# Weight-load and constant-load overlap, and reordered mix, gate, key-value and zero-fill work in the attention block

A Trainium2 kernel in raw Bass, reviewed for correctness before it was run.

## The reference

~~~python
import numpy as np
import jax
import jax.numpy as jnp
def _softmax(x, axis=-1):
    return jax.nn.softmax(x, axis=axis)
def _gelu(x):
    return jax.nn.gelu(x, approximate=True)
def _silu(x):
    return jax.nn.silu(x)
def _sigmoid(x):
    return jax.nn.sigmoid(x)
def _layernorm(x, axis=-1, eps=1e-05):
    m = jnp.mean(x, axis=axis, keepdims=True)
    v = jnp.var(x, axis=axis, keepdims=True)
    return (x - m) / jnp.sqrt(v + eps)
def _scatter_add(tgt, idx, src, axis=0):
    return tgt.at[idx].add(src)
def _segment_sum(src, seg, n):
    return jax.ops.segment_sum(src, seg, n)
kernel_name = 'mk_seq_preln_d1_jaxref_r4_c3c013'
def setup_inputs(seed: int=0):
    np.random.seed(seed)
    _w = jnp.asarray
    def _L0_attn_setup():
        import jax, jax.numpy as jnp
        import numpy as np
        B, T, C = (4, 512, 512)
        H = 32
        N = C // H
        N_LAYER = 12
        LAYER_ID = 6
        EPS = 1e-05 * 144
        key = jax.random.key(seed)
        ks = jax.random.split(key, 8)
        r01 = LAYER_ID / N_LAYER
        r1a0 = 1.0 - LAYER_ID / N_LAYER
        ddd = jnp.arange(C, dtype=jnp.float32) / C
        time_maa_k = (ddd ** r1a0).reshape(1, 1, C)
        time_maa_v = time_maa_k + 0.3 * r01
        time_maa_r = (ddd ** (0.5 * r1a0)).reshape(1, 1, C)
        time_maa_g = time_maa_r
        h = jnp.arange(H, dtype=jnp.float32) / (H - 1)
        time_decay = (-6.0 + 5.0 * h ** (0.7 + 0.3 * r01)).reshape(H, 1)
        zigzag = (((jnp.arange(H) + 1) % 3).astype(jnp.float32) - 1.0) * 0.1
        time_faaaa = (r01 * (1.0 - h) + zigzag).reshape(H, 1)
        def W(k):
            return jax.random.normal(k, (C, C), dtype=jnp.float32) * 0.02
        return {'x': jax.random.normal(ks[0], (B, T, C), dtype=jnp.float32), 'time_maa_k': time_maa_k, 'time_maa_v': time_maa_v, 'time_maa_r': time_maa_r, 'time_maa_g': time_maa_g, 'time_decay': time_decay, 'time_faaaa': time_faaaa, 'Wr': W(ks[1]), 'Wk': W(ks[2]), 'Wv': W(ks[3]), 'Wg': W(ks[4]), 'Wo': W(ks[5]), 'gamma': jnp.ones((C,), jnp.float32), 'beta': jnp.zeros((C,), jnp.float32)}
    _L0_attn_in = _L0_attn_setup()
    def _L0_ffn_setup():
        import jax, jax.numpy as jnp
        import numpy as np
        key = jax.random.key(seed)
        k1, k2, k3, k4, k5 = jax.random.split(key, 5)
        B, L, H, N = (2, 512, 512, 2048)
        x = jax.random.normal(k1, (B, L, H), dtype=jnp.float32)
        W0 = jax.random.normal(k2, (N, H), dtype=jnp.float32) * (1.0 / np.sqrt(H))
        bias0 = jax.random.normal(k3, (N,), dtype=jnp.float32) * 0.02
        W1 = jax.random.normal(k4, (H, N), dtype=jnp.float32) * (1.0 / np.sqrt(N))
        bias1 = jax.random.normal(k5, (H,), dtype=jnp.float32) * 0.02
        return {'x': x, 'W0': W0, 'bias0': bias0, 'W1': W1, 'bias1': bias1}
    _L0_ffn_in = _L0_ffn_setup()
    _d = {'L0_attn_x': _L0_attn_in['x'], 'L0_attn_time_maa_k': _L0_attn_in['time_maa_k'], 'L0_attn_time_maa_v': _L0_attn_in['time_maa_v'], 'L0_attn_time_maa_r': _L0_attn_in['time_maa_r'], 'L0_attn_time_maa_g': _L0_attn_in['time_maa_g'], 'L0_attn_time_decay': _L0_attn_in['time_decay'], 'L0_attn_time_faaaa': _L0_attn_in['time_faaaa'], 'L0_attn_Wr': _L0_attn_in['Wr'], 'L0_attn_Wk': _L0_attn_in['Wk'], 'L0_attn_Wv': _L0_attn_in['Wv'], 'L0_attn_Wg': _L0_attn_in['Wg'], 'L0_attn_Wo': _L0_attn_in['Wo'], 'L0_attn_gamma': _L0_attn_in['gamma'], 'L0_attn_beta': _L0_attn_in['beta'], 'L0_ffn_W0': _L0_ffn_in['W0'], 'L0_ffn_bias0': _L0_ffn_in['bias0'], 'L0_ffn_W1': _L0_ffn_in['W1'], 'L0_ffn_bias1': _L0_ffn_in['bias1']}
    _x0 = _d['L0_attn_x']
    _d['L0_attn_x'] = jax.random.normal(jax.random.fold_in(jax.random.key(seed), 1), (4, 2048, 512), dtype=_x0.dtype)
    del _x0
    return _d
def reference(L0_attn_x, L0_attn_time_maa_k, L0_attn_time_maa_v, L0_attn_time_maa_r, L0_attn_time_maa_g, L0_attn_time_decay, L0_attn_time_faaaa, L0_attn_Wr, L0_attn_Wk, L0_attn_Wv, L0_attn_Wg, L0_attn_Wo, L0_attn_gamma, L0_attn_beta, L0_ffn_W0, L0_ffn_bias0, L0_ffn_W1, L0_ffn_bias1):
    def _L0_attn_ref(x, time_maa_k, time_maa_v, time_maa_r, time_maa_g, time_decay, time_faaaa, Wr, Wk, Wv, Wg, Wo, gamma, beta):
        import jax, jax.numpy as jnp
        import numpy as np
        B, T, C = (4, 512, 512)
        H = 32
        N = C // H
        N_LAYER = 12
        LAYER_ID = 6
        EPS = 1e-05 * 144
        B, T, C = x.shape
        Hh = time_decay.shape[0]
        Nn = C // Hh
        Q = 64 if T % 64 == 0 else 128 if T % 128 == 0 else T
        nC = T // Q
        xx = jnp.pad(x, ((0, 0), (1, 0), (0, 0)))[:, :T] - x
        xk = x + xx * time_maa_k
        xv = x + xx * time_maa_v
        xr = x + xx * time_maa_r
        xg = x + xx * time_maa_g
        r = (xr @ Wr.T).reshape(B, T, Hh, Nn).transpose(0, 2, 1, 3)
        k = (xk @ Wk.T).reshape(B, T, Hh, Nn).transpose(0, 2, 3, 1)
        v = (xv @ Wv.T).reshape(B, T, Hh, Nn).transpose(0, 2, 1, 3)
        g = jax.nn.silu(xg @ Wg.T)
        w = jnp.exp(-jnp.exp(time_decay))
        u = time_faaaa
        ws = (w ** Q).reshape(1, Hh, 1, 1)
        qa = jnp.arange(Q)
        wk = (w ** (Q - 1 - qa)[None, :]).reshape(1, Hh, 1, Q)
        wb = (w ** qa[None, :]).reshape(1, Hh, Q, 1)
        i = qa[:, None]
        j = qa[None, :]
        pw = w.reshape(Hh, 1, 1) ** jnp.maximum(i - j - 1, 0)[None]
        w_mat = jnp.where(i > j, pw, jnp.where(i == j, u.reshape(Hh, 1, 1), jnp.zeros((), x.dtype))).reshape(1, Hh, Q, Q)
        rr = r.reshape(B, Hh, nC, Q, Nn).transpose(2, 0, 1, 3, 4)
        kk = k.reshape(B, Hh, Nn, nC, Q).transpose(3, 0, 1, 2, 4)
        vv = v.reshape(B, Hh, nC, Q, Nn).transpose(2, 0, 1, 3, 4)
        def step(state, inp):
            rc, kc, vc = inp
            att = rc @ kc * w_mat
            yc = att @ vc + rc @ state * wb
            new_state = ws * state + kc * wk @ vc
            return (new_state, yc)
        state0 = jnp.zeros((B, Hh, Nn, Nn), x.dtype)
        _, ys = jax.lax.scan(step, state0, (rr, kk, vv))
        y = ys.transpose(1, 0, 3, 2, 4).reshape(B, T, Hh, Nn)
        mu = jnp.mean(y, axis=-1, keepdims=True)
        var = jnp.mean(jnp.square(y - mu), axis=-1, keepdims=True)
        yn = ((y - mu) / jnp.sqrt(var + EPS)).reshape(B, T, C) * gamma + beta
        out = yn * g @ Wo.T
        return out
    def _L0_ffn_ref(x, W0, bias0, W1, bias1):
        import jax, jax.numpy as jnp
        import numpy as np
        B, L, H = x.shape
        X = x.reshape(-1, H).astype(jnp.float16)
        D = jnp.dot(X.astype(jnp.float32), W0.T) + bias0
        D = jax.nn.gelu(D, approximate=False).astype(jnp.float16)
        E = jnp.dot(D.astype(jnp.float32), W1.T) + bias1
        return E.astype(jnp.float16).reshape(B, L, H)
    x = L0_attn_x
    x = x + _L0_attn_ref(_layernorm(x, axis=-1), L0_attn_time_maa_k, L0_attn_time_maa_v, L0_attn_time_maa_r, L0_attn_time_maa_g, L0_attn_time_decay, L0_attn_time_faaaa, L0_attn_Wr, L0_attn_Wk, L0_attn_Wv, L0_attn_Wg, L0_attn_Wo, L0_attn_gamma, L0_attn_beta)
    x = x + _L0_ffn_ref(_layernorm(x, axis=-1), L0_ffn_W0, L0_ffn_bias0, L0_ffn_W1, L0_ffn_bias1)
    return x
_drawn_inputs = setup_inputs
def setup_inputs(seed=0):
    import zlib
    import numpy as np
    out = dict(_drawn_inputs(seed))
    spreads = {'L0_attn_gamma': (1.0, 0.6), 'L0_attn_beta': (0.0, 0.8)}
    factors = {'L0_attn_time_faaaa': 8.0, 'L0_ffn_bias0': 4.946, 'L0_ffn_bias1': 3.532}
    for name, (base, spread) in spreads.items():
        noise = np.random.default_rng([zlib.crc32(name.encode()), seed]).standard_normal(out[name].shape)
        drawn = base * np.exp(spread * noise) if base else spread * noise
        out[name] = jnp.asarray(drawn.astype(out[name].dtype))
    for name, factor in factors.items():
        out[name] = (out[name] * factor).astype(out[name].dtype)
    return out
~~~

## The kernel before

This version passed the check below.

Parts that the change does not touch are left out, as marked.

~~~python
from contextlib import ExitStack
import numpy as np
import concourse.bass as bass
from concourse import mybir
F32, F16, I32 = mybir.dt.float32, mybir.dt.float16, mybir.dt.int32
ALU = mybir.AluOpType
ACT = mybir.ActivationFunctionType
AX = mybir.AxisListType
P = 128
C = 512
H, N = 32, 16
G = C // P
HID = 2048
Q = 64
BT, NT = 256, 2
NCH = BT // Q
T = 2048
FT, FN = 512, 4
LN_EPS = 1e-5
GN_EPS = 1e-5 * 144
KS = 2.0 ** 10
ATT_S = 2.0 ** -5
STATE_S = 2.0 ** -7
YG_S = 2.0 ** -1
EXP_BITS = 0x7F800000
RSQRT_MAGIC = 0x5F3759DF
class Step:
    def __init__(self, nc, ctx, name, per, unit=1, passed=None):
        self.sem = ctx.enter_context(nc.semaphore(name))
# ... lines 30 to 33 left out
    def wait(self, eng, block, k=None):
        value = (block * self.per + (self.per if k is None else k)) * self.unit
        if not isinstance(value, int) or value > 0:
            eng.wait_ge(self.sem, value)
    def wait_apart(self, eng, block, k=None):
        self.wait(eng, block, k)
        if not isinstance(block, int):
            eng.sem_inc(self.passed, 1)
def rsqrt(eng, step, block, x, y, t, first):
    half = dict(scalar=-0.5, in1=x, op0=ALU.mult, op1=ALU.mult)
    newton = [lambda: eng.tensor_tensor(t, y, y, ALU.mult),
              lambda: eng.scalar_tensor_tensor(out=t, in0=t, **half),
              lambda: eng.scalar_tensor_tensor(out=y, in0=t, scalar=1.5, in1=y, op0=ALU.add, op1=ALU.mult)]
    guess = [lambda: eng.tensor_scalar(t.bitcast(I32), x.bitcast(I32), 1, None, ALU.logical_shift_right),
             lambda: eng.tensor_scalar(y.bitcast(I32), t.bitcast(I32), -1.0, float(RSQRT_MAGIC), ALU.mult, ALU.add)]
    for k, instruction in enumerate(guess + 3 * newton):
        step.done(instruction())
        yield
        step.wait(eng, block, first + k + 1)
def in_turn(*parts):
    parts = list(parts)
    while parts:
        parts = [part for part in parts if next(part, parts) is None]
RSQRT_STEPS = 11
def load_weights(nc, ctx, tag, units, rho, scl, centre, ident16, centring):
    nu, nw = len(units), rho.shape[1]
    with ExitStack() as own:
        raw = own.enter_context(nc.sbuf_tensor(f"{tag}raw", [P, nu, G, C], F32))
        nat = own.enter_context(nc.sbuf_tensor(f"{tag}nat", [P, 2, 2, G, C], F16))
        junk = own.enter_context(nc.sbuf_tensor(f"{tag}junk", [P, G * C], F32))
        sums = own.enter_context(nc.sbuf_tensor(f"{tag}sums", [P, nu, G], F32))
        most = own.enter_context(nc.sbuf_tensor(f"{tag}most", [P, nw], F32))
        tps = own.enter_context(nc.psum_tensor(f"{tag}tps", [P, 4, 2 * C], F16))
        cps = own.enter_context(nc.psum_tensor(f"{tag}cps", [P, 4, C], F32))
        landed = [Step(nc, own, f"{tag}landed{u}", 1, 16) for u in range(nu)]
        s_cen = Step(nc, own, f"{tag}cen", 1)
        s_cent = Step(nc, own, f"{tag}cent", 1)
        s_sum = Step(nc, own, f"{tag}sum", 1)
        s_max = Step(nc, own, f"{tag}max", 1)
        s_all = Step(nc, own, f"{tag}all", 1)
        s_norm = Step(nc, own, f"{tag}norm", 1)
        s_scl = Step(nc, own, f"{tag}scl", 1)
        s_hi = Step(nc, own, f"{tag}hi", 1)
        s_lo = Step(nc, own, f"{tag}lo", 1)
        s_tr = Step(nc, own, f"{tag}tr", 4)
        s_evd = Step(nc, own, f"{tag}evd", 2)
        s_eva = Step(nc, own, f"{tag}eva", 2)
        cols = [c for _, c, _ in units]
        def evacuate(eng, u, hl, step):
            dst = units[u][2]
            for half in range(2):
                s_tr.wait(eng, u, 2 * hl + half + 1)
                out, src = dst[:, hl, 2 * half:2 * half + 2, :], tps[:, 2 * hl + half, :].rearrange(
                    "p (k c) -> p k c", k=2)
                step.done(eng.activation(out, src, ACT.Copy) if hl else eng.tensor_copy(out, src))
        with nc.Block() as block:
            @block.sync
            def _(eng):
                for u, (src, _, _) in enumerate(units):
                    landed[u].done(eng.dma_start(raw[:, u, :, :], src.rearrange("(b p) c -> p b c", p=P)))
            @block.scalar
            def _(eng):
                for u in range(nu):
                    landed[u].wait(eng, 0)
                    if u == centre:
                        s_cent.wait(eng, 0)
                    for b in range(G):
                        k = u * G + b
                        s_sum.wait(eng, k - 1)
                        s_sum.done(eng.activation(junk[:, 0:C], raw[:, u, b, :], ACT.Square,
                                                  accum_out=sums[:, u, b:b + 1]))
                s_all.wait(eng, 0)
                s_norm.done(eng.activation(rho, most[:, :], ACT.Sqrt))
                for u in range(nu):
                    s_scl.wait(eng, 3)
                    s_tr.wait(eng, u - 2)
                    s_hi.done(eng.activation(nat[:, u % 2, 0, :, :], raw[:, u, :, :], ACT.Identity,
                                             scale=scl[:, cols[u]:cols[u] + 1]))
                    if u:
                        evacuate(eng, u - 1, 1, s_eva)
                evacuate(eng, nu - 1, 1, s_eva)
            @block.gpsimd
            def _(eng):
                s_max.wait(eng, nw - 1)
                s_all.done(eng.partition_all_reduce(most[:, :], most[:, :], P, bass.bass_isa.ReduceOp.max))
            @block.vector
            def _(eng):
                if centre is not None:
                    s_cen.wait(eng, 0)
                    s_cent.done(eng.tensor_copy(raw[:, centre, :, :], cps[:, :, :]))
                for w in range(nw):
                    us = [u for u in range(nu) if cols[u] == w]
                    s_sum.wait(eng, us[-1] * G + G - 1)
                    s_max.done(eng.tensor_reduce(most[:, w:w + 1], sums[:, us[0]:us[-1] + 1, :], AX.XY, ALU.max))
                s_norm.wait(eng, 0)
                s_scl.done(eng.tensor_scalar(rho, rho, 1e-12, None, ALU.max))
                s_scl.wait(eng, 0)
                s_scl.done(eng.tensor_scalar(rho.bitcast(I32), rho.bitcast(I32), EXP_BITS, None, ALU.bitwise_and))
                s_scl.wait(eng, 1)
                s_scl.done(eng.reciprocal(scl, rho))
                s_scl.wait(eng, 2)
                s_scl.done(eng.tensor_scalar(scl, scl, KS, None, ALU.mult))
                for u in range(nu):
                    s_scl.wait(eng, 3)
                    s_hi.wait(eng, u)
                    s_lo.done(eng.scalar_tensor_tensor(
                        out=nat[:, u % 2, 1, :, :].rearrange("p b c -> p (b c)"),
                        in0=raw[:, u, :, :].rearrange("p b c -> p (b c)"),
                        scalar=scl[:, cols[u]:cols[u] + 1],
                        in1=nat[:, u % 2, 0, :, :].rearrange("p b c -> p (b c)"),
                        op0=ALU.mult, op1=ALU.subtract))
                    if u:
                        evacuate(eng, u - 1, 0, s_evd)
                evacuate(eng, nu - 1, 0, s_evd)
            @block.tensor
            def _(eng):
                if centre is not None:
                    landed[centre].wait(eng, 0)
                    for b in range(G):
                        mm = eng.matmul(cps[:, b, :], centring, raw[:, centre, b, :], start=True, stop=True)
                    s_cen.done(mm)
                for u in range(nu):
                    for hl in range(2):
                        (s_lo if hl else s_hi).wait(eng, u)
                        for half in range(2):
                            (s_eva if hl else s_evd).wait(eng, u - 1, half + 1)
                            for kk in range(2):
                                for b in range(G):
                                    k = 2 * half + kk
                                    tr = eng.transpose(tps[:, 2 * hl + half, kk * C + b * P:kk * C + (b + 1) * P],
                                                       nat[:, u % 2, hl, b, k * P:(k + 1) * P], ident16)
                            s_tr.done(tr)
def attention(nc, ctx, x, x1_out, maas, weights, decay, bonus, gamma, beta, consts, nb):
    def sb(name, shape, dt=F32):
        return ctx.enter_context(nc.sbuf_tensor(name, shape, dt))
    def ps(name, shape, dt=F32):
        return ctx.enter_context(nc.psum_tensor(name, shape, dt))
    s_passed = ctx.enter_context(nc.semaphore("a_passed"))
    def step(name, per, unit=1):
        return Step(nc, ctx, name, per, unit, s_passed)
    ident = sb("ident", [P, P])
    ident16 = sb("ident16", [P, P], F16)
    centring = sb("centring", [P, P])
    WT = sb("WT", [P, 5, 2, G, C], F16)
    rho = sb("rho", [P, 5])
    scl = sb("scl", [P, 5])
    maa = sb("maa", [P, 4, G])
    wmask = sb("wmask", [P, NT * 8, Q])
    headmask = sb("headmask", [P, P])
    wb = sb("wb", [P, H])
    wk = sb("wk", [P, H])
    ws = sb("ws", [P, G])
    wsf = sb("wsf", [P, G])
    flag = sb("flag", [P, nb + 1])
    gam = sb("gam", [P, G])
    bet = sb("bet", [P, G])
    gn_eps = sb("gn_eps", [P, 1])
    half_rho_g = sb("half_rho_g", [P, 1])
    out_scale = sb("out_scale", [P, 1])
    s_const = step("s_const", 1, 16)
    with nc.Block() as block:
        @block.sync
        def _(eng):
            s_const.done(eng.dma_start(ident[:, :], consts["ident"]))
            s_const.done(eng.dma_start(ident16[:, :], consts["ident16"]))
            s_const.done(eng.dma_start(centring[:, :], consts["centring"]))
            s_const.done(eng.dma_start(headmask[:, :], consts["headmask"]))
            s_const.wait(eng, 3)
    K_, R_, V_, G_, O_ = range(5)
    load_weights(nc, ctx, "a", [(weights[w], w, WT[:, w, :, :, :]) for w in range(5)],
                 rho[:, :], scl[:, :], V_, ident16[:, :], centring[:, :])
    with ExitStack() as own:
        def tb(name, shape):
            return own.enter_context(nc.sbuf_tensor(name, shape, F32))
        dist = tb("dist", [P, Q])
        after = tb("after", [P, Q])
        same = tb("same", [P, Q])
        ages = tb("ages", [P, 2])
        ep = tb("ep", [P, NT * 8])
        up = tb("up", [P, NT * 8])
        un = tb("un", [P, H])
        en = tb("en", [P, H])
        ec = tb("ec", [P, G])
        diag = tb("diag", [P, NT * 8, Q])
        s_in = Step(nc, own, "t_in", 1, 16)
        s_e = Step(nc, own, "t_e", 1)
        s_n = Step(nc, own, "t_n", 1)
        s_x = Step(nc, own, "t_x", 1)
        s_t = Step(nc, own, "t_t", 1)
        nin = 0
        with nc.Block() as block:
            loads = [(dist[:, :], consts["dist"]), (after[:, :], consts["after"]), (same[:, :], consts["same"]),
                     (ages[:, :], consts["ages"]),
                     (en[:, :], decay.rearrange("h o -> (h o)").partition_broadcast(P)),
                     (un[:, :], bonus.rearrange("h o -> (h o)").partition_broadcast(P))]
            for h in range(8):
                loads.append((ec[N * h:N * h + N, :],
                              decay.rearrange("(g h) o -> h (g o)", h=8)[h].partition_broadcast(N)))
            for m, v in enumerate(maas):
                loads.append((maa[:, m, :], v.rearrange("a b (g p) -> p (a b g)", p=P)))
            loads += [(gam[:, :], gamma.rearrange("(g p) -> p g", p=P)), (bet[:, :], beta.rearrange("(g p) -> p g", p=P))]
            nin = len(loads)
            @block.sync
            def _(eng):
                for dst, src in loads:
                    s_in.done(eng.dma_start(dst, src, allow_slow_non_contiguous=True))
            @block.scalar
            def _(eng):
                s_in.wait(eng, nin - 1)
                for t in (en, ec):
                    s_e.done(eng.activation(t[:, :], t[:, :], ACT.Exp))
                s_n.wait(eng, 5)
                for q in range(NT * 8):
                    s_x.done(eng.activation(wmask[:, q, :], dist[:, :], ACT.Exp, scale=ep[:, q:q + 1]))
                s_x.done(eng.activation(wb[:, :], wb[:, :], ACT.Exp))
                s_x.done(eng.activation(wk[:, :], wk[:, :], ACT.Exp))
                s_x.done(eng.activation(ws[:, :], ec[:, :], ACT.Exp, scale=-float(Q)))
            @block.vector
            def _(eng):
                nq = NT * 8
                s_in.wait(eng, nin - 1)
                s_e.wait(eng, 1)
                s_n.done(eng.tensor_scalar(wb[:, :], en[:, :], ages[:, 0:1], None, ALU.mult))
                s_n.done(eng.tensor_scalar(wk[:, :], en[:, :], ages[:, 1:2], None, ALU.mult))
                for p in range(2):
                    half = slice(Q * p, Q * p + Q)
                    s_n.done(eng.tensor_scalar(ep[half, :], en[half, p:H:2], -1.0, None, ALU.mult))
                    s_n.done(eng.tensor_copy(up[half, :], un[half, p:H:2]))
                s_n.wait(eng, 5)
                s_n.done(eng.tensor_tensor(diag[:, :, :], same[:, :].unsqueeze(1).to_broadcast([P, nq, Q]),
                                           up[:, :].unsqueeze(2).to_broadcast([P, nq, Q]), ALU.mult))
                s_x.wait(eng, nq + 2)
                s_t.done(eng.tensor_tensor(wmask[:, :, :], wmask[:, :, :],
                                           after[:, :].unsqueeze(1).to_broadcast([P, nq, Q]), ALU.mult))
                s_t.wait(eng, 0)
                s_n.wait(eng, 6)
                s_t.done(eng.tensor_tensor(wmask[:, :, :], wmask[:, :, :], diag[:, :, :], ALU.add))
                s_t.done(eng.tensor_scalar(wb[:, :], wb[:, :], ATT_S / STATE_S, None, ALU.mult))
                s_t.done(eng.tensor_scalar(wk[:, :], wk[:, :], STATE_S / KS, None, ALU.mult))
                s_t.done(eng.tensor_scalar(gam[:, :], gam[:, :], YG_S / (2 * KS), None, ALU.mult))
                s_t.done(eng.tensor_scalar(bet[:, :], bet[:, :], YG_S / (2 * KS), None, ALU.mult))
                s_t.done(eng.memset(flag[:, :], 1.0))
                s_t.wait(eng, 6)
                s_t.done(eng.memset(flag[:, 0:nb + 1:T // BT], 0.0))
                s_t.done(eng.tensor_tensor(gn_eps[:, :], rho[:, K_:K_ + 1], rho[:, R_:R_ + 1], ALU.mult))
                s_t.wait(eng, 8)
                s_t.done(eng.tensor_tensor(gn_eps[:, :], gn_eps[:, :], rho[:, V_:V_ + 1], ALU.mult))
                s_t.wait(eng, 9)
                s_t.done(eng.reciprocal(gn_eps[:, :], gn_eps[:, :]))
# ... lines 283 to 285 left out
                s_t.done(eng.tensor_scalar(gn_eps[:, :], gn_eps[:, :], GN_EPS * ATT_S ** 2, None, ALU.mult))
                s_t.done(eng.tensor_scalar(half_rho_g[:, :], rho[:, G_:G_ + 1], 0.5 / KS, None, ALU.mult))
                s_t.done(eng.tensor_tensor(out_scale[:, :], rho[:, G_:G_ + 1], rho[:, O_:O_ + 1], ALU.mult))
                s_t.wait(eng, 14)
                s_t.done(eng.tensor_scalar(out_scale[:, :], out_scale[:, :], 1.0 / (KS * YG_S), None, ALU.mult))
# ... lines 291 to 299 left out
    rT = sb("rT", [P, 2, G, BT], F16)
    kx = sb("kx", [P, 2 * G, NCH, 2, Q], F16)
    rx = sb("rx", [P, 2, G, 4, BT], F16)
    kN = sb("kN", [P, NT, 2, C], F16)
# ... lines 304 to 312 left out
    S = sb("S", [P, C])
# ... lines 314 to 324 left out
    Y = ps("Y", [P, 2, C])
# ... lines 326 to 387 left out
    PASSES = ((0, 0), (0, 1), (1, 0))
# ... lines 389 to 416 left out
    def pe_block(eng, n, tail, ahead):
# ... lines 418 to 471 left out
        def att_v(c):
# ... lines 473 to 478 left out
            for q in range(16):
                for i, (a, b) in enumerate(PASSES):
                    mm = eng.matmul(out[:, 2 * N * q:2 * N * (q + 1)], att[:, cc, a, Q * q:Q * q + Q],
                                    vbd[:, t, cc, b, :, N * q:N * q + N],
                                    start=(i == 0), stop=(i == 2))
            s_av.done(mm)
        def from_state(c):
# ... lines 486 to 489 left out
            for g in range(G):
                for i, (a, b) in enumerate(PASSES):
                    mm = eng.matmul(Y[Q * cc:Q * cc + Q, 1, rows(g)], rT[:, a, g, Q * c:Q * c + Q],
                                    Shl[:, cc, b, rows(g)], start=(i == 0), stop=(i == 2))
            s_in.done(mm)
        def kv_sum(c):
            t, cc = c // 2, c % 2
            s_km.wait(eng, n, c) if c else s_km.wait(eng, n - 1)
# ... lines 498 to 502 left out
            for g in range(G):
                for i, (a, b) in enumerate(PASSES):
                    mm = eng.matmul(kvp[:, rows(g)], kN[part, t, a, rows(g)], vw[part, t, b, rows(g)],
                                    start=(i == 0), stop=(i == 2))
# ... lines 507 to 509 left out
                mixed(3)
            if ahead:
                s_xT.wait(eng, n + 1, half + 1)
            s_pG.done(pe_project_T(eng, big[:, half, :], 3, 3, half))
        def out_tile(t):
            if tail:
                s_gT.wait(eng, n, t + 1)
                pe_tail_Wo(eng, n - 1, t)
        scores(0)
        gate(0)
        kv_sum(0)
        scores(1)
        att_v(0)
        from_state(0)
        gate(1)
        kv_sum(1)
        scores(2)
        att_v(1)
        from_state(1)
        out_tile(0)
        kv_sum(2)
        scores(3)
        att_v(2)
        from_state(2)
        out_tile(1)
        kv_sum(3)
        att_v(3)
        from_state(3)
    def dve_ln(eng, n):
        s_xa.wait(eng, n)
        for t in range(NT):
            s_bn.done(eng.bn_stats(bn[:, t, :], xa[:, t, :]))
            yield
        for t in range(NT):
            s_bn.wait_apart(eng, n, t + 1)
            s_bn.done(eng.bn_aggr(mv[:, t, :], bn[:, t, :]))
            yield
        s_bn.wait(eng, n)
        s_ln.done(eng.tensor_scalar(ln_a[:, :], mv[:, :, 1], LN_EPS, None, ALU.add))
        yield
        s_ln.wait(eng, n, 1)
        yield from rsqrt(eng, s_ln, n, ln_a[:, :], ln_r[:, :], ln_t[:, :], 1)
        s_ln.done(eng.scalar_tensor_tensor(out=ln_n[:, :], in0=mv[:, :, 0], scalar=-1.0, in1=ln_r[:, :],
                                           op0=ALU.mult, op1=ALU.mult))
# ... lines 554 to 557 left out
    def dve_carry(eng, n):
        s_mix.wait(eng, n - 1)
        s_carry.done(eng.tensor_scalar(xnT[:, :, 0:1], xnT[:, :, BT:BT + 1], flag[:, bass.ds(n, 1)],
                                       None, ALU.mult))
    def dve_mix(eng, n, m):
        if m == 0:
            s_dx.wait(eng, n)
        s_ml.wait(eng, n, m - 1) if m >= 2 else s_ml.wait(eng, n - 1, m + 3)
        for g in range(G):
            last = eng.scalar_tensor_tensor(out=mixf[:, m % 2, g, :], in0=dx[:, g, :], scalar=maa[:, m, g:g + 1],
                                            in1=xnT[:, g, 1:BT + 1], op0=ALU.mult, op1=ALU.add)
            if g == G - 1:
                s_mix.done(last)
            yield
    def dve_lo(eng, projected, dst, half):
        g2 = slice(2 * half, 2 * half + 2)
        return eng.scalar_tensor_tensor(out=dst[:, 1, g2, :], in0=projected.rearrange("p (g t) -> p g t", g=2),
                                        scalar=1.0 / KS, in1=dst[:, 0, g2, :], op0=ALU.mult, op1=ALU.subtract)
    def dve_gated(eng, n):
        s_af.wait(eng, n)
# ... lines 578 to 587 left out
    def dve_normalize(eng, n):
        dve_variance(eng, n, 1)
        yield
        s_gs.wait(eng, n)
        s_gn.done(eng.tensor_scalar(gn_a[:, :, :], gn_s[:, :, :], 1.0 / N, gn_eps[:, 0:1], ALU.mult, ALU.add))
        yield
        s_gn.wait(eng, n, 1)
        yield from rsqrt(eng, s_gn, n, gn_a[:, :, :], gn_r[:, :, :], gn_t[:, :, :], 1)
        for t in range(NT):
            s_yn.done(eng.tensor_tensor(y[:, t, :].rearrange("p (h d) -> p h d", h=H),
                                        y[:, t, :].rearrange("p (h d) -> p h d", h=H),
                                        gn_r[:, t, :].unsqueeze(2).to_broadcast([P, H, N]), ALU.mult))
            yield
    def dve_block(eng, n, tail, ahead):
        def mix_and_k():
            yield from dve_mix(eng, n, 2)
            for half in range(2):
                yield
                yield
                s_kh.wait(eng, n, half + 1)
                s_kl.done(dve_lo(eng, sc[:, half, :], kT, half))
        chains = [mix_and_k()]
        if tail:
            chains.append(dve_normalize(eng, n - 1))
        if ahead:
            chains.insert(0, dve_ln(eng, n + 1))
        in_turn(*chains)
        def weigh(c):
            for x in range(2):
                s_sc.wait(eng, n, 2 * c + x + 1)
                s_al.wait(eng, n, 2 * c - 1 + x) if c else s_al.wait(eng, n - 1, 2 * NCH - 1 + x)
                s_am.done(eng.tensor_tensor(att32[:, x, :], sc[:, x, :],
                                            wmask[:, 8 * x:8 * x + 8, :].rearrange("p q i -> p (q i)"), ALU.mult))
        for half in range(2):
            s_rh.wait(eng, n, half + 1)
            s_rl.done(dve_lo(eng, big[:, half, :], rT, half))
        in_turn(dve_mix(eng, n, 3))
        for t in range(NT):
            s_pV.wait(eng, n, t + 1)
            s_vw.done(eng.tensor_tensor(vw32[:, t, :].rearrange("p (h d) -> p h d", h=H),
                                        Y[:, t, :].rearrange("p (h d) -> p h d", h=H),
                                        wk[:, :].unsqueeze(2).to_broadcast([P, H, N]), ALU.mult))
            if t:
                weigh(0)
            else:
                if ahead:
# ... lines 634 to 650 left out
        def state(c):
            s_kv.wait(eng, n, c + 1)
            out, src = (b[:, :].rearrange("p (g c) -> p g c", g=G) for b in (kv, kvp))
            mask = headmask[:, :].unsqueeze(1).to_broadcast([P, G, P])
            if c < NCH - 1:
                s_km.done(eng.tensor_tensor(out, src, mask, ALU.mult))
            else:
                s_km.done(eng.scalar_tensor_tensor(out=out, in0=src, scalar=flag[:, bass.ds(n + 1, 1)], in1=mask,
                                                   op0=ALU.mult, op1=ALU.mult))
            s_km.wait(eng, n, c + 1)
            s_Sw.wait(eng, n, c) if c else s_Sw.wait(eng, n - 1)
            s_Sl.wait(eng, n, c) if c else s_Sl.wait(eng, n - 1)
            s_S.done(eng.tensor_tensor(S[:, :], kv[:, :], Sw[:, :], ALU.add))
        def gate(half):
            s_tg.wait(eng, n, half + 1)
# ... lines 666 to 669 left out
        def take_y(t):
            s_in.wait(eng, n, 2 * t + 2)
            s_av.wait(eng, n, 2 * t + 2)
            s_yi.done(eng.tensor_tensor(yi[:, :].rearrange("p (h d) -> p h d", h=H),
# ... lines 674 to 709 left out
    def act_xT(eng, n):
# ... lines 711 to 713 left out
        for t in range(NT):
            s_X.wait(eng, n, t + 1)
            s_xT.done(eng.activation(xnT[:, :, 1 + P * t:1 + P * t + P],
                                     big[:, t, :].rearrange("p (g t) -> p g t", g=G), ACT.Copy))
    def act_mix_hi(eng, n, m):
        s_mix.wait(eng, n, m + 1)
        (s_pK, s_pR, s_pV, s_pG)[m].wait(eng, n - 1)
        s_mh.done(eng.activation(mix[:, m, 0, :, :], mixf[:, m % 2, :, :], ACT.Copy))
    def act_gated(eng, n):
        s_yT.wait(eng, n)
        for g in range(G):
            s_af.done(eng.activation(ygT[:, g, :].rearrange("p (t i) -> p t i", t=NT), big[:, :, rows(g)],
                                     ACT.Identity, bias=bet[:, g:g + 1], scale=gam[:, g:g + 1]))
    def act_gated_hi(eng, n):
        for t in range(NT):
            s_yg.wait(eng, n, t + 1)
            s_ygh.done(eng.activation(yg[:, 0, :, rows(t)], ygT[:, :, rows(t)], ACT.Copy))
    def act_block(eng, n, tail, ahead):
        def project_hi(projected, done, dst, half, src):
            projected.wait(eng, n, half + 1)
            done.done(eng.activation(dst[:, 0, 2 * half:2 * half + 2, :],
                                     src[:, half, :].rearrange("p (g t) -> p g t", g=2), ACT.Copy, scale=1.0 / KS))
        def k_tokens(t):
            s_kt.wait(eng, n, t + 1)
# ... lines 738 to 748 left out
        s_kx.wait(eng, n - 1)
        s_kt.wait(eng, n - 1)
        for half in range(2):
            project_hi(s_pK, s_kh, kT, half, sc)
        act_mix_hi(eng, n, 2)
        s_rx.wait(eng, n - 1)
        s_in.wait(eng, n - 1)
        for half in range(2):
            project_hi(s_pR, s_rh, rT, half, big)
        if ahead:
            act_norm(eng, n + 1)
        if tail:
            s_ml.wait(eng, n, 1)
            act_gated(eng, n - 1)
        k_tokens(0)
        v_hi(0)
        act_mix_hi(eng, n, 3)
        vw_hi(0)
        if ahead:
            act_xT(eng, n + 1)
        v_hi(1)
        vw_hi(1)
        def weights_hi(c):
            s_av.wait(eng, n, c - 1) if c >= 2 else s_av.wait(eng, n - 1, NCH - 1 + c)
            for x in range(2):
                s_am.wait(eng, n, 2 * c + x + 1)
                s_ah.done(eng.activation(att[:, c % 2, 0, C * x:C * x + C], att32[:, x, :], ACT.Copy))
        def state_hi(c):
            b = (c + 1) % 2
            s_S.wait(eng, n, c + 1)
            s_in.wait(eng, n, c) if c else s_in.wait(eng, n - 1)
            s_Sh.done(eng.activation(Shl[:, b, 0, :], S[:, :], ACT.Copy))
        def gate(half):
            s_pG.wait(eng, n, half + 1)
# ... lines 783 to 792 left out
        if ahead:
            act_mix_hi(eng, n + 1, 0)
        state_hi(0)
        gate(0)
        weights_hi(1)
        if ahead:
            act_mix_hi(eng, n + 1, 1)
        gate(1)
        state_hi(1)
# ... lines 802 to 843 left out
    def sp_block(eng, n, tail, ahead, load):
        s_sc.wait_apart(eng, n - 1)
        s_kl.wait_apart(eng, n)
        for b in range(8):
            p = b % 2
            s_kx.done(eng.dma_start(kx[N * b:N * b + N, :, :, p, :],
                                    kT[N * b:N * b + N, :, :, :].rearrange("p a g (c j) -> p (a g) c j", j=Q)))
        s_rl.wait_apart(eng, n)
        for q in range(4):
            s_rx.done(eng.dma_start(rx[32 * q:32 * q + 32, :, :, q, :], rT[32 * q:32 * q + 32, :, :, :]))
        for t in range(NT):
            s_vl.wait_apart(eng, n, t + 1)
            s_av.wait_apart(eng, n - 1, 2 * t + 2)
            for c in range(2):
                for p in range(2):
                    s_vbd[t].done(eng.dma_start(vbd[Q * p:Q * p + Q, t, c, :, p, :], vN[Q * c:Q * c + Q, t, :, p, :]))
        if load:
            s_X.wait_apart(eng, n + 1)
# ... lines 862 to 867 left out
    def every_block(eng, block_fn, extra=False):
        if extra:
            block_fn(eng, 0, False, True, True)
            with eng.Fori(1, nb - 2) as n:
                block_fn(eng, n, True, True, True)
            block_fn(eng, nb - 2, True, True, False)
            block_fn(eng, nb - 1, True, False, False)
        else:
            block_fn(eng, 0, False, True)
            with eng.Fori(1, nb - 1) as n:
                block_fn(eng, n, True, True)
            block_fn(eng, nb - 1, True, False)
    with nc.Block() as block:
        @block.sync
        def _(eng):
            s_xa.done(eng.dma_start(xa[:, :, :], x_rows(x, 0)))
            s_X.wait(eng, 0)
            s_xa.done(eng.dma_start(xa[:, :, :], x_rows(x, 1)))
            s_zero.wait(eng, 2)
            every_block(eng, sp_block, True)
            s_x1.wait(eng, nb - 1)
            s_st.done(eng.dma_start(x_rows(x1_out, nb - 1), x1[:, :, :]))
            s_st.wait(eng, nb - 1)
        @block.tensor
        def _(eng):
            for t in range(NT):
                pe_X(eng, 0, t)
            s_zero.wait(eng, 4)
            every_block(eng, pe_block)
            s_x1.wait(eng, nb - 2)
            pe_tail_yT(eng, nb - 1)
            for t in range(NT):
                pe_tail_Wo(eng, nb - 1, t)
        @block.vector
        def _(eng):
            s_zero.done(eng.memset(kx[:, :, :, :, :].rearrange("p a c b t -> p (a c b t)").bitcast(F32), 0.0))
            s_zero.done(eng.memset(rx[:, :, :, :, :].rearrange("p a g b t -> p (a g b t)").bitcast(F32), 0.0))
            s_zero.done(eng.memset(vbd[:, :, :, :, :, :].rearrange("p t c a b d -> p (t c a b d)").bitcast(F32), 0.0))
            s_zero.done(eng.memset(Sw[:, :], 0.0))
            s_zero.done(eng.memset(Shl[:, 0, :, :].rearrange("p a c -> p (a c)").bitcast(F32), 0.0))
            in_turn(dve_ln(eng, 0))
            s_carry.done(eng.memset(xnT[:, :, 0:1], 0.0))
            dve_dx(eng, 0)
            for m in range(2):
                in_turn(dve_mix(eng, 0, m))
            every_block(eng, dve_block)
            in_turn(dve_normalize(eng, nb - 1))
            dve_gated(eng, nb - 1)
            for t in range(NT):
                dve_residual(eng, nb - 1, t)
        @block.scalar
        def _(eng):
            act_norm(eng, 0)
            act_xT(eng, 0)
            for m in range(2):
                act_mix_hi(eng, 0, m)
            every_block(eng, act_block)
            s_ygl.wait(eng, nb - 2)
            act_gated(eng, nb - 1)
            act_gated_hi(eng, nb - 1)
        @block.gpsimd
        def _(eng):
            for m in range(2):
                pool_mix_lo(eng, 0, m)
            every_block(eng, pool_block)
            pool_gated_lo(eng, nb - 1)
def ffn(nc, ctx, xio_in, out, W0, bias0, W1, bias1, consts, nb):
    def sb(name, shape, dt=F32):
        return ctx.enter_context(nc.sbuf_tensor(name, shape, dt))
    def ps(name, shape, dt=F32):
        return ctx.enter_context(nc.psum_tensor(name, shape, dt))
    s_passed = ctx.enter_context(nc.semaphore("f_passed"))
    def step(name, per, unit=1):
        return Step(nc, ctx, name, per, unit, s_passed)
    def rows(t):
        return slice(P * t, P * t + P)
    NH = HID // P
    ident16 = sb("f_ident16", [P, P], F16)
    W0T = sb("W0T", [P, 2, G, HID], F16)
    W1T = sb("W1T", [P, 2, NH, C], F16)
    rho = sb("f_rho", [P, 2])
    scl = sb("f_scl", [P, 2])
    b0 = sb("b0", [P, NH])
    b1 = sb("b1", [P, C])
    f_const = step("f_const", 1, 16)
    f_scale = step("f_scale", 1)
    with nc.Block() as block:
        @block.sync
        def _(eng):
            f_const.done(eng.dma_start(ident16[:, :], consts["ident16"]))
            f_const.done(eng.dma_start(b0[:, :], bias0.rearrange("(g p) -> p g", p=P),
                                       allow_slow_non_contiguous=True))
            f_const.done(eng.dma_start(b1[:, :], bias1.partition_broadcast(P)))
            f_const.wait(eng, 2)
    units = [(W0[C * u:C * u + C, :], 0, W0T[:, :, :, C * u:C * u + C]) for u in range(4)]
    units += [(W1[:, C * u:C * u + C], 1, W1T[:, :, G * u:G * u + G, :]) for u in range(4)]
    load_weights(nc, ctx, "f", units[0:4], rho[:, 0:1], scl[:, 0:1], None, ident16[:, :], None)
    load_weights(nc, ctx, "h", [(a, 0, c) for a, _, c in units[4:8]], rho[:, 1:2], scl[:, 1:2], None,
                 ident16[:, :], None)
    x1 = sb("f_x1", [P, 2, FN, C])
    bn = sb("f_bn", [P, FN, 6])
    mv = sb("f_mv", [P, FN, 2])
    ln_a, ln_r, ln_t, ln_n = (sb(f"f_ln_{c}", [P, FN]) for c in "artn")
    xh = sb("f_xh", [P, FN, C], F16)
    xT = sb("f_xT", [P, G, FT], F16)
    hT = sb("f_hT", [P, NH, FT], F16)
    e16 = sb("f_e16", [P, FN, C], F16)
    o = sb("f_o", [P, FN, C])
# ... lines 976 to 1081 left out
    with nc.Block() as block:
# ... lines 1083 to 1110 left out
        def _(eng):
            every_block(eng, pool_block)
def build(nc, a, consts, x1, out):
    tiles = lambda v: v.rearrange("b (t p) c -> (b t) p c", p=P)
    ntok = a["L0_attn_x"].shape[0] * a["L0_attn_x"].shape[1]
# ... lines 1116 to 1123 left out
_INS = ['L0_attn_x', 'L0_attn_time_maa_k', 'L0_attn_time_maa_v', 'L0_attn_time_maa_r', 'L0_attn_time_maa_g',
# ... lines 1125 to 1140 left out
def kernel(**inputs):
# ... lines 1142 to 1145 left out
    for name in _INS:
        v = np.ascontiguousarray(inputs[name])
        arrays[f"in_{name}"] = v
        aps[name] = nc.dram_tensor(f"in_{name}", v.shape, mybir.dt.from_np(v.dtype), kind="ExternalInput").ap()
    for name, v in constants().items():
        v = np.ascontiguousarray(v)
        arrays[f"const_{name}"] = v
        consts[name] = nc.dram_tensor(f"const_{name}", v.shape, mybir.dt.from_np(v.dtype), kind="ExternalInput").ap()
    shape = inputs["L0_attn_x"].shape
    tiles = shape[0] * shape[1] // P
    x1 = nc.dram_tensor("x1_dram", (tiles, P, C), F32, kind="Internal").ap()
    out = nc.dram_tensor("out", shape, F32, kind="ExternalOutput").ap()
# ... lines 1158 to 1161 left out
~~~

## The change

The change shortens start-up by folding the constant and parameter loads into the weight-loading block, fetching the matrix to be centred first and taking its norm last. The five zero fills move from the Vector engine to GpSimd, with the tensor engine waiting only for the first two and sync for all five. Inside the attention block, the fourth mix is computed earlier on the Vector and Scalar engines, and the first key-value sum is issued before the first gate projection, so that the tensor engine idles less.

~~~diff
--- before.py
+++ after.py
@@ -54,9 +54,9 @@
     parts = list(parts)
     while parts:
         parts = [part for part in parts if next(part, parts) is None]
 RSQRT_STEPS = 11
-def load_weights(nc, ctx, tag, units, rho, scl, centre, ident16, centring):
+def load_weights(nc, ctx, tag, units, rho, scl, centre, ident16, centring, load_first, load_last, s_const):
     nu, nw = len(units), rho.shape[1]
     with ExitStack() as own:
         raw = own.enter_context(nc.sbuf_tensor(f"{tag}raw", [P, nu, G, C], F32))
         nat = own.enter_context(nc.sbuf_tensor(f"{tag}nat", [P, 2, 2, G, C], F16))
@@ -78,8 +78,9 @@
         s_tr = Step(nc, own, f"{tag}tr", 4)
         s_evd = Step(nc, own, f"{tag}evd", 2)
         s_eva = Step(nc, own, f"{tag}eva", 2)
         cols = [c for _, c, _ in units]
+        by_norm = sorted(range(nu), key=lambda u: u == centre)
         def evacuate(eng, u, hl, step):
             dst = units[u][2]
             for half in range(2):
                 s_tr.wait(eng, u, 2 * hl + half + 1)
@@ -88,18 +89,21 @@
                 step.done(eng.activation(out, src, ACT.Copy) if hl else eng.tensor_copy(out, src))
         with nc.Block() as block:
             @block.sync
             def _(eng):
-                for u, (src, _, _) in enumerate(units):
+                load_first(eng)
+                for u in sorted(range(nu), key=lambda u: u != centre):
+                    src = units[u][0]
                     landed[u].done(eng.dma_start(raw[:, u, :, :], src.rearrange("(b p) c -> p b c", p=P)))
+                load_last(eng)
             @block.scalar
             def _(eng):
-                for u in range(nu):
+                for i, u in enumerate(by_norm):
                     landed[u].wait(eng, 0)
                     if u == centre:
                         s_cent.wait(eng, 0)
                     for b in range(G):
-                        k = u * G + b
+                        k = i * G + b
                         s_sum.wait(eng, k - 1)
                         s_sum.done(eng.activation(junk[:, 0:C], raw[:, u, b, :], ACT.Square,
                                                   accum_out=sums[:, u, b:b + 1]))
                 s_all.wait(eng, 0)
@@ -120,11 +124,11 @@
             def _(eng):
                 if centre is not None:
                     s_cen.wait(eng, 0)
                     s_cent.done(eng.tensor_copy(raw[:, centre, :, :], cps[:, :, :]))
-                for w in range(nw):
+                for w in sorted(range(nw), key=lambda w: centre is not None and w == cols[centre]):
                     us = [u for u in range(nu) if cols[u] == w]
-                    s_sum.wait(eng, us[-1] * G + G - 1)
+                    s_sum.wait(eng, by_norm.index(us[-1]) * G + G - 1)
                     s_max.done(eng.tensor_reduce(most[:, w:w + 1], sums[:, us[0]:us[-1] + 1, :], AX.XY, ALU.max))
                 s_norm.wait(eng, 0)
                 s_scl.done(eng.tensor_scalar(rho, rho, 1e-12, None, ALU.max))
                 s_scl.wait(eng, 0)
@@ -146,8 +150,9 @@
                         evacuate(eng, u - 1, 0, s_evd)
                 evacuate(eng, nu - 1, 0, s_evd)
             @block.tensor
             def _(eng):
+                s_const.wait(eng, 1)
                 if centre is not None:
                     landed[centre].wait(eng, 0)
                     for b in range(G):
                         mm = eng.matmul(cps[:, b, :], centring, raw[:, centre, b, :], start=True, stop=True)
@@ -190,19 +195,9 @@
     gn_eps = sb("gn_eps", [P, 1])
     half_rho_g = sb("half_rho_g", [P, 1])
     out_scale = sb("out_scale", [P, 1])
     s_const = step("s_const", 1, 16)
-    with nc.Block() as block:
-        @block.sync
-        def _(eng):
-            s_const.done(eng.dma_start(ident[:, :], consts["ident"]))
-            s_const.done(eng.dma_start(ident16[:, :], consts["ident16"]))
-            s_const.done(eng.dma_start(centring[:, :], consts["centring"]))
-            s_const.done(eng.dma_start(headmask[:, :], consts["headmask"]))
-            s_const.wait(eng, 3)
     K_, R_, V_, G_, O_ = range(5)
-    load_weights(nc, ctx, "a", [(weights[w], w, WT[:, w, :, :, :]) for w in range(5)],
-                 rho[:, :], scl[:, :], V_, ident16[:, :], centring[:, :])
     with ExitStack() as own:
         def tb(name, shape):
             return own.enter_context(nc.sbuf_tensor(name, shape, F32))
         dist = tb("dist", [P, Q])
@@ -219,28 +214,31 @@
         s_e = Step(nc, own, "t_e", 1)
         s_n = Step(nc, own, "t_n", 1)
         s_x = Step(nc, own, "t_x", 1)
         s_t = Step(nc, own, "t_t", 1)
-        nin = 0
+        loads = [(dist[:, :], consts["dist"]), (after[:, :], consts["after"]), (same[:, :], consts["same"]),
+                 (ages[:, :], consts["ages"]),
+                 (ident[:, :], consts["ident"]), (headmask[:, :], consts["headmask"]),
+                 (en[:, :], decay.rearrange("h o -> (h o)").partition_broadcast(P)),
+                 (un[:, :], bonus.rearrange("h o -> (h o)").partition_broadcast(P)),
+                 (gam[:, :], gamma.rearrange("(g p) -> p g", p=P)), (bet[:, :], beta.rearrange("(g p) -> p g", p=P))]
+        for h in range(8):
+            loads.append((ec[N * h:N * h + N, :],
+                          decay.rearrange("(g h) o -> h (g o)", h=8)[h].partition_broadcast(N)))
+        for m, v in enumerate(maas):
+            loads.append((maa[:, m, :], v.rearrange("a b (g p) -> p (a b g)", p=P)))
+        def load_first(eng):
+            s_const.done(eng.dma_start(centring[:, :], consts["centring"]))
+            s_const.done(eng.dma_start(ident16[:, :], consts["ident16"]))
+        def load_last(eng):
+            for dst, src in loads:
+                s_in.done(eng.dma_start(dst, src, allow_slow_non_contiguous=True))
+            s_in.wait(eng, len(loads) - 1)
+        load_weights(nc, ctx, "a", [(weights[w], w, WT[:, w, :, :, :]) for w in range(5)],
+                     rho[:, :], scl[:, :], V_, ident16[:, :], centring[:, :], load_first, load_last, s_const)
         with nc.Block() as block:
-            loads = [(dist[:, :], consts["dist"]), (after[:, :], consts["after"]), (same[:, :], consts["same"]),
-                     (ages[:, :], consts["ages"]),
-                     (en[:, :], decay.rearrange("h o -> (h o)").partition_broadcast(P)),
-                     (un[:, :], bonus.rearrange("h o -> (h o)").partition_broadcast(P))]
-            for h in range(8):
-                loads.append((ec[N * h:N * h + N, :],
-                              decay.rearrange("(g h) o -> h (g o)", h=8)[h].partition_broadcast(N)))
-            for m, v in enumerate(maas):
-                loads.append((maa[:, m, :], v.rearrange("a b (g p) -> p (a b g)", p=P)))
-            loads += [(gam[:, :], gamma.rearrange("(g p) -> p g", p=P)), (bet[:, :], beta.rearrange("(g p) -> p g", p=P))]
-            nin = len(loads)
-            @block.sync
-            def _(eng):
-                for dst, src in loads:
-                    s_in.done(eng.dma_start(dst, src, allow_slow_non_contiguous=True))
             @block.scalar
             def _(eng):
-                s_in.wait(eng, nin - 1)
                 for t in (en, ec):
                     s_e.done(eng.activation(t[:, :], t[:, :], ACT.Exp))
                 s_n.wait(eng, 5)
                 for q in range(NT * 8):
@@ -250,9 +248,8 @@
                 s_x.done(eng.activation(ws[:, :], ec[:, :], ACT.Exp, scale=-float(Q)))
             @block.vector
             def _(eng):
                 nq = NT * 8
-                s_in.wait(eng, nin - 1)
                 s_e.wait(eng, 1)
                 s_n.done(eng.tensor_scalar(wb[:, :], en[:, :], ages[:, 0:1], None, ALU.mult))
                 s_n.done(eng.tensor_scalar(wk[:, :], en[:, :], ages[:, 1:2], None, ALU.mult))
                 for p in range(2):
@@ -515,10 +512,10 @@
             if tail:
                 s_gT.wait(eng, n, t + 1)
                 pe_tail_Wo(eng, n - 1, t)
         scores(0)
+        kv_sum(0)
         gate(0)
-        kv_sum(0)
         scores(1)
         att_v(0)
         from_state(0)
         gate(1)
@@ -605,8 +602,9 @@
                 yield
                 yield
                 s_kh.wait(eng, n, half + 1)
                 s_kl.done(dve_lo(eng, sc[:, half, :], kT, half))
+            yield from dve_mix(eng, n, 3)
         chains = [mix_and_k()]
         if tail:
             chains.append(dve_normalize(eng, n - 1))
         if ahead:
@@ -620,9 +618,8 @@
                                             wmask[:, 8 * x:8 * x + 8, :].rearrange("p q i -> p (q i)"), ALU.mult))
         for half in range(2):
             s_rh.wait(eng, n, half + 1)
             s_rl.done(dve_lo(eng, big[:, half, :], rT, half))
-        in_turn(dve_mix(eng, n, 3))
         for t in range(NT):
             s_pV.wait(eng, n, t + 1)
             s_vw.done(eng.tensor_tensor(vw32[:, t, :].rearrange("p (h d) -> p h d", h=H),
                                         Y[:, t, :].rearrange("p (h d) -> p h d", h=H),
@@ -754,16 +751,16 @@
         s_rx.wait(eng, n - 1)
         s_in.wait(eng, n - 1)
         for half in range(2):
             project_hi(s_pR, s_rh, rT, half, big)
+        act_mix_hi(eng, n, 3)
         if ahead:
             act_norm(eng, n + 1)
         if tail:
             s_ml.wait(eng, n, 1)
             act_gated(eng, n - 1)
         k_tokens(0)
         v_hi(0)
-        act_mix_hi(eng, n, 3)
         vw_hi(0)
         if ahead:
             act_xT(eng, n + 1)
         v_hi(1)
@@ -882,30 +879,25 @@
         def _(eng):
             s_xa.done(eng.dma_start(xa[:, :, :], x_rows(x, 0)))
             s_X.wait(eng, 0)
             s_xa.done(eng.dma_start(xa[:, :, :], x_rows(x, 1)))
-            s_zero.wait(eng, 2)
+            s_zero.wait(eng, 4)
             every_block(eng, sp_block, True)
             s_x1.wait(eng, nb - 1)
             s_st.done(eng.dma_start(x_rows(x1_out, nb - 1), x1[:, :, :]))
             s_st.wait(eng, nb - 1)
         @block.tensor
         def _(eng):
             for t in range(NT):
                 pe_X(eng, 0, t)
-            s_zero.wait(eng, 4)
+            s_zero.wait(eng, 1)
             every_block(eng, pe_block)
             s_x1.wait(eng, nb - 2)
             pe_tail_yT(eng, nb - 1)
             for t in range(NT):
                 pe_tail_Wo(eng, nb - 1, t)
         @block.vector
         def _(eng):
-            s_zero.done(eng.memset(kx[:, :, :, :, :].rearrange("p a c b t -> p (a c b t)").bitcast(F32), 0.0))
-            s_zero.done(eng.memset(rx[:, :, :, :, :].rearrange("p a g b t -> p (a g b t)").bitcast(F32), 0.0))
-            s_zero.done(eng.memset(vbd[:, :, :, :, :, :].rearrange("p t c a b d -> p (t c a b d)").bitcast(F32), 0.0))
-            s_zero.done(eng.memset(Sw[:, :], 0.0))
-            s_zero.done(eng.memset(Shl[:, 0, :, :].rearrange("p a c -> p (a c)").bitcast(F32), 0.0))
             in_turn(dve_ln(eng, 0))
             s_carry.done(eng.memset(xnT[:, :, 0:1], 0.0))
             dve_dx(eng, 0)
             for m in range(2):
@@ -926,8 +918,13 @@
             act_gated(eng, nb - 1)
             act_gated_hi(eng, nb - 1)
         @block.gpsimd
         def _(eng):
+            s_zero.done(eng.memset(Sw[:, :], 0.0))
+            s_zero.done(eng.memset(Shl[:, 0, :, :].rearrange("p a c -> p (a c)").bitcast(F32), 0.0))
+            s_zero.done(eng.memset(kx[:, :, :, :, :].rearrange("p a c b t -> p (a c b t)").bitcast(F32), 0.0))
+            s_zero.done(eng.memset(rx[:, :, :, :, :].rearrange("p a g b t -> p (a g b t)").bitcast(F32), 0.0))
+            s_zero.done(eng.memset(vbd[:, :, :, :, :, :].rearrange("p t c a b d -> p (t c a b d)").bitcast(F32), 0.0))
             for m in range(2):
                 pool_mix_lo(eng, 0, m)
             every_block(eng, pool_block)
             pool_gated_lo(eng, nb - 1)
@@ -949,22 +946,22 @@
     scl = sb("f_scl", [P, 2])
     b0 = sb("b0", [P, NH])
     b1 = sb("b1", [P, C])
     f_const = step("f_const", 1, 16)
+    f_b1 = step("f_b1", 1, 16)
     f_scale = step("f_scale", 1)
-    with nc.Block() as block:
-        @block.sync
-        def _(eng):
-            f_const.done(eng.dma_start(ident16[:, :], consts["ident16"]))
-            f_const.done(eng.dma_start(b0[:, :], bias0.rearrange("(g p) -> p g", p=P),
-                                       allow_slow_non_contiguous=True))
-            f_const.done(eng.dma_start(b1[:, :], bias1.partition_broadcast(P)))
-            f_const.wait(eng, 2)
+    def load_first(eng):
+        f_const.done(eng.dma_start(ident16[:, :], consts["ident16"]))
+        f_const.done(eng.dma_start(b0[:, :], bias0.rearrange("(g p) -> p g", p=P), allow_slow_non_contiguous=True))
+    def load_last(eng):
+        f_b1.done(eng.dma_start(b1[:, :], bias1.partition_broadcast(P)))
+        f_b1.wait(eng, 0)
     units = [(W0[C * u:C * u + C, :], 0, W0T[:, :, :, C * u:C * u + C]) for u in range(4)]
     units += [(W1[:, C * u:C * u + C], 1, W1T[:, :, G * u:G * u + G, :]) for u in range(4)]
-    load_weights(nc, ctx, "f", units[0:4], rho[:, 0:1], scl[:, 0:1], None, ident16[:, :], None)
+    load_weights(nc, ctx, "f", units[0:4], rho[:, 0:1], scl[:, 0:1], None, ident16[:, :], None,
+                 load_first, load_last, f_const)
     load_weights(nc, ctx, "h", [(a, 0, c) for a, _, c in units[4:8]], rho[:, 1:2], scl[:, 1:2], None,
-                 ident16[:, :], None)
+                 ident16[:, :], None, lambda eng: None, lambda eng: None, f_const)
     x1 = sb("f_x1", [P, 2, FN, C])
     bn = sb("f_bn", [P, FN, 6])
     mv = sb("f_mv", [P, FN, 2])
     ln_a, ln_r, ln_t, ln_n = (sb(f"f_ln_{c}", [P, FN]) for c in "artn")
~~~

## The check

The check is the build for the chip, then a run in the instruction-level simulator with its race detector on. The run must end, and the outputs must be finite and agree with the reference within bounds. The ways it can end:

A. it passes
B. a data race: two accesses to the same memory (SBUF, PSUM or DRAM) that nothing orders, a PSUM bank conflict among them
C. a semaphore race: a wait that different increments can meet, or an increment or clear that is not ordered with a wait and can change what the wait sees
D. deadlock or hang: instructions wait on each other for ever, whether the build finds the cycle, the simulator stops, or the run times out
E. NaN or inf turns up in an output or on the way
F. wrong values: finite, but they differ from the reference by more than the check allows
G. a read of memory that was never written or still holds another tile's data, or an access out of bounds
H. the build refuses the kernel: no space, an operand or instruction that the hardware rules do not allow, or a check of the builder such as low-precision accumulation
I. the chip stops the program with an error

## The review, before the run

**Constants.** `s_const.wait(eng, 1)` is (1+1)*16 = 32, exactly the two DMAs of `load_first` (`centring`, `ident16`). It stands before the first matmul. `f_const` also reaches 32 (`ident16`, `b0`), and the wait in the "h" call is already met. `b1` has its own semaphore, which sync waits on.

`loads` holds 4+2+2+2+8+4 = 22 entries. `s_in.wait(eng, len(loads) - 1)` asks for 22*16 = 352, so every load must land. Sync then leaves the block, and Scalar and Vector start the next one. The old code already handed `ident16` from a sync wait across a block end to the tensor engine, so dropping the `nin` waits is sound.

**Norm order.** With `centre` = 2, `by_norm` is [0,1,3,4,2].
- Scalar numbers its squares `i * G + b`. For w = 3 the Vector wait is index 2*4+3, value 12, the last square of unit 3.
- For w = 2 the value is 20.
- With `centre=None` the order is the identity, and the wait for the single column is 16.
- Centring stays ordered by `landed[centre]`, `s_cen` and `s_cent`. No engine waits on something behind itself.

**Space.** The temporaries (about 5 KiB per partition) now live beside `raw` (40 KiB), `nat` (16 KiB), `junk` (8 KiB) and `WT` (40 KiB). That is far under the limit. PSUM use is unchanged.

**Zero fills.** GpSimd writes `Sw`, `Shl`, `kx`, `rx`, `vbd` in that order.
- Sync waits for 5 before any DMA into the last three.
- The tensor engine waits for 2. It sees the zeros of `kx`, `rx` and `vbd` through the DMA semaphores, because sync passed value 5 before issuing those DMAs.
- The Vector engine no longer writes `Sw`, yet `state(0)` reads it in block 0, where `s_Sw.wait(eng, n - 1)` is zero. `s_kv.wait(eng, n, c + 1)` closes this: kv_sum(0) follows the tensor engine's wait for `Sw` and `Shl`.
- `state_hi(1)` rewrites `Shl[:, 0]` after `s_S`, on the same chain.

**Fourth mix.** `dve_mix(eng, n, 3)` reuses `mixf[:, 1]`. `s_ml.wait(eng, n, m - 1)` asks for two lows of block n, so mix 1 has been consumed. Those lows were made in block n-1 or the prologue, so the chain cannot stall on later work. `s_mix` still counts 2 then 3. `act_mix_hi` waits for `s_pG` of n-1 before overwriting `mix[:, 3]`. The writes to `xnT` and the carry still follow all four mixes.

**Least trusted place: `big` in the last block.** There `ahead` is false, so `gate(0)` has no `s_xT` wait. `act_gated(n-1)` reads `big`. Formerly `mixed(3)` implied that read was over, since Scalar did mix 3 after `act_gated`. Now mix 3 precedes it, and that implication is gone.

The same change puts `kv_sum(0)` ahead of `gate(0)`. Its operands `kN` and `vw` come from `k_tokens(0)` and `vw_hi(0)`, which Scalar issues after `act_gated`. So the overwrite is still ordered, provided the hidden waits of `kv_sum` cover its own operands, as they must. In other blocks `s_xT` orders it.

**Deadlock from that swap.** In blocks with `ahead`, `gate(0)` already needed `act_xT`, which Scalar runs after `vw_hi(0)`. Scalar and Vector therefore reach `vw_hi(0)` without `gate(0)`. `kvp` is free by `s_km.wait(eng, n - 1)`. The hidden GpSimd order would have to put something needing this block's gate before the low part of `vw`; nothing visible suggests it.

**Numerics.** The arithmetic and operand values are the same; only issue order and the engine of the fills change.

Remaining doubt: hidden lines of `pool_block`, `kv_sum` and `pe_block` that may lean on the old order.

A 79%, B 10%, C 2%, D 4%, E 1%, F 1%, G 1%, H 1%, I 1%

Forecast: A

## The result

The version passed the check.

## Which parts matter

Each of these was run through the same check:

- the change without its part at lines 101 to 150 (from `k = u * G + b`) of the kernel before: deadlocked ("DeadlockException: Deadlock detected! / simulate(): machine quiescent with 56 timeline(s) still parked — deadlock: /   core 0 I-103: parked on DeviceAcquire { device: Engine { engine: Activation, component: WAIT_STAGE }, role: OTHER, parts: DeviceParts { mask: 65535, mode: 0 } }")

## Why

The run with a part left out decides one place: the numbering of the norms. The other points below rest on reading.

**Norm numbering.** With `centre` = 2, `by_norm` is [0, 1, 3, 4, 2]. Before each square Scalar runs `s_sum.wait(eng, k - 1)`, which asks for the value k. Only Scalar's own squares raise this semaphore.

With `k = i * G + b`, k equals the number of squares already issued, so the wait always points back. The left-out part begins at `k = u * G + b`, and the loop over `by_norm` stays outside it. With the old index, units 0 and 1 bring the count to 8. The first square of unit 3 then has k = 12, so its wait asks for 12.

In code order the waiter is that wait. The squares that could raise the count further, those of units 3, 4 and 2, all stand behind it in the same Scalar stream. Scalar therefore waits for its own later instructions. The tool reports a deadlock with Activation parked at `WAIT_STAGE`. It names no semaphore, so tying the message to `s_sum` is by count.

**Vector's side of the same order.** The wait on `by_norm.index(us[-1]) * G + G - 1` asks for 12 for w = 3, 16 for w = 4 and 20 for w = 2, each the last square of its unit. The old index for w = 2 asks for 12, which is met before unit 2's squares begin. With the old loop order over w kept as well, the reduction could then read unwritten `sums`; in the new loop order w = 2 comes after w = 4, whose old index asks for 20. This was not run alone.

**Constants.** The tensor engine no longer starts behind a block that waited for the constants. `s_const.wait(eng, 1)` asks for 32, the two DMAs of `load_first`. It does not lean on `landed[centre]`: in the Trainium skill, "DMA: Bandwidth & Descriptors" says that completion is not first-in first-out per issuing engine. This wait also falls inside the left-out range. Dropping a wait cannot cause the deadlock, and that run does not show what its absence alone would do.

**Parameters.** `s_in.wait(eng, len(loads) - 1)` counts all 22 loads (352) before sync leaves the block. The old constant block relied on the same hand-over.

**Zero fills.** Order and counts changed together. GpSimd fills `Sw`, `Shl`, `kx`, `rx`, `vbd`.
- The tensor engine waits for two fills, exactly the first pair.
- Sync waits for five before it writes `kx`, `rx` or `vbd`.
- Sync's old `s_zero.wait(eng, 2)` would by itself have covered only the fills up to `kx` (not run).
- Vector reads `Sw` in `state(0)` without a direct wait on the fill. `s_kv.wait(eng, n, c + 1)` follows kv_sum(0), which stands after the tensor engine's wait.

**Fourth mix.** It reuses `mixf[:, 1]` behind `s_ml.wait(eng, n, m - 1)`, that is, two lows of the block. `act_mix_hi` waits for `s_pG` of n - 1 before it overwrites `mix[:, 3]`. Both waits came along with the moved work.

**Not settled.** In the last block `gate(0)` has no `s_xT` wait, and mix 3 now precedes `act_gated`, which reads `big`. The pass shows the overwrite is ordered or did not trip the detector. The link through kv_sum(0) and `vw_hi(0)` goes through waits in lines left out. No run separates the `kv_sum(0)`/`gate(0)` swap, the mix move or the fills.

## On a chip

The five fills now run on GpSimd, whose later work in the attention block is in lines left out. In the Trainium skill, "GPSIMD Engine Reference" states that consecutive Pool instructions do not order the eight cores against each other, so any later Pool instruction reading partitions filled by another core needs a wait. The fills write each partition in place, but nothing shown tells whether a simulator pass covers this.

## The review in hindsight

The forecast was right. The deciding step was the count of the reordered norms: "Scalar numbers its squares `i * G + b`", with Vector's waits worked out as 12 and 20. The run with that part left out, read together with the count, shows the new numbering was needed to keep the block from stopping.

One thing was thinner than it should be. "No engine waits on something behind itself" was stated without counting a place where the new order could break it, Scalar's own `s_sum.wait(eng, k - 1)`. Setting k = 12 against 8 finished squares would have shown how much depends on `i` replacing `u`.

The least trust went to `big` in the last block. That is a fair choice, with the reliance on unseen waits stated openly, and no run isolates it.

## What to carry to other kernels

When a loop's visiting order changes, recount each semaphore index derived from the loop variable, on the producer and on every consumer. A count on one semaphore shared by all items must follow the position in the new order, not the item's name; otherwise an engine can wait for its own later instructions, as the count for the old index shows. When DMAs move into the block that uses their data, give the consumer its own wait for the full count, because issue order on one queue does not order completion.
